# A change to a kernel

A Trainium2 kernel in Tile for eight cores. Each change is traced through the code before it is run; then its result is given, and at the end why.

## The inputs

From the reference program:

~~~python
kernel_name = 'mk_sandwich_d1_jaxref_r4_8dcafb'
~~~

The reference program's inputs, by name, type and shape, before any split over the cores:

~~~text
L0_attn_x: bfloat16 [2, 2048, 256]
L0_attn_norm_w: bfloat16 [256]
L0_attn_in_proj_w: bfloat16 [1024, 256]
L0_attn_conv_w: bfloat16 [512, 4]
L0_attn_conv_b: bfloat16 [512]
L0_attn_x_proj_w: bfloat16 [48, 512]
L0_attn_dt_proj_w: bfloat16 [512, 16]
L0_attn_dt_proj_b: bfloat16 [512]
L0_attn_A_log: bfloat16 [512, 16]
L0_attn_D: bfloat16 [512]
L0_attn_out_proj_w: bfloat16 [256, 512]
L0_ffn_w1_w: bfloat16 [1024, 256]
L0_ffn_w1_s: bfloat16 [1024]
L0_ffn_w2_w: bfloat16 [1024, 256]
L0_ffn_w2_s: bfloat16 [1024]
L0_ffn_h1_w: bfloat16 [1024, 1024]
L0_ffn_h1_s: bfloat16 [1024]
L0_ffn_h2_w: bfloat16 [1024, 1024]
L0_ffn_h2_s: bfloat16 [1024]
L0_ffn_w3_w: bfloat16 [256, 1024]
L0_ffn_w3_s: bfloat16 [256]
~~~

## The kernel

This version passes the check below. Lines that stand in the diff are not repeated here, as marked.

~~~python
import numpy as np
from concourse import mybir
import concourse.bass as bass
F = mybir.dt.float32
B = mybir.dt.bfloat16
AF = mybir.ActivationFunctionType
OP = mybir.AluOpType
G = [list(range(8))]
ALL = ("core_a", "core_b", "hbm")
NCH = 4
W = 64
CT = 8 * W
def input_shard_spec():
    return {
        "L0_attn_A_log": (("core_b", "hbm"), None),
        "L0_ffn_w1_w": (ALL, None),
        "L0_ffn_w1_s": (ALL,),
        "L0_ffn_w2_w": (ALL, None),
        "L0_ffn_w2_s": (ALL,),
        "L0_ffn_h1_w": (ALL, None),
        "L0_ffn_h1_s": (ALL,),
        "L0_ffn_h2_w": (ALL, None),
        "L0_ffn_h2_s": (ALL,),
        "L0_ffn_w3_w": (None, ALL),
    }
def kernel(tc, ins, outs):
    nc = tc.nc
    ins = {k: v[tuple(slice(None) for _ in v.shape)] for k, v in ins.items()}
    x = ins["L0_attn_x"]
    out = outs[0]
    pid = nc.partition_id()
    bat = pid // 4
    prev = (pid + 7) % 8
    bc_dram = [nc.dram_tensor("bc_dram0", [32, 2, 8, W], B), nc.dram_tensor("bc_dram1", [32, 6, 8, W], B)]
    from contextlib import ExitStack
    with ExitStack() as st:
        cst = st.enter_context(tc.sbuf_pool(name="cst", bufs=1))
        psY = st.enter_context(tc.psum_pool(name="psY", bufs=2))
# ... lines 39 to 44 stand in the diff
        def ps1():
            return psS.tile([128, 512], F, name="s1")
        def ps2():
            return psF.tile([128, 2, 512], F, name="f2")
        ident = cst.tile([128, 128], B, name="ident")
        nc.gpsimd.memset(ident[:], 1.0)
        nc.gpsimd.affine_select(out=ident[:], in_=ident[:], compare_op=OP.is_equal, fill=0.0, base=0,
                                pattern=[[-1, 128]], channel_multiplier=1)
        mhalf = cst.tile([128, 8], F, name="mhalf")
        nc.gpsimd.memset(mhalf[:], -0.5)
        ones = cst.tile([1, 512], B, name="ones")
        nc.vector.memset(ones[:], 1.0)
        xt = cst.tile([128, NCH, 256], B, name="xt")
        xh = pre.tile([6, 256], B, name="xh")
        xh2 = pre.tile([18, 256], B, name="xh2")
        wn = pre.tile([128, 8, 256], B, name="wn")
        cw = pre.tile([128, 4, 4], B, name="cw")
        def load_x(eng, b, c0, c1):
            xb = x[b].rearrange("(c r i) e -> i c r e", c=NCH, r=8)
            eng.dma_start(out=xt[b * W:(b + 1) * W, c0:c1, :].unsqueeze(2), in_=xb[:, c0:c1, bass.ds(pid, 1), :])
        def load_halo(eng, b, c):
            off = prev * W + (W - 3) if c == 0 else pid * W + (c * CT - 3)
            s = c * 2 + b if c == 0 else c * 2 + b - 2
            t = xh if c == 0 else xh2
# ... lines 69 to 75 stand in the diff
        msk = pre.tile([6, 1], F, name="msk")
        mtab = np.ones((8, 6, 1), np.float32)
        mtab[0, 0:6] = 0.0
        mdr = nc.inline_tensor(mtab, name="mtab")
        nc.scalar.dma_start(out=msk[:], in_=mdr[bass.ds(pid, 1), :, :].rearrange("a p o -> (a p) o"))
        rows = pre.tile([6, 128], B, name="rows")
        nc.scalar.dma_start(out=rows[4:6, :], in_=ins["L0_attn_norm_w"].rearrange("(o p) -> o p", p=128))
        nc.scalar.dma_start(out=rows[0:4, :], in_=ins["L0_attn_D"].rearrange("(o p) -> o p", p=128))
        cb_row = pre.tile([1, 512], B, name="cb_row")
        nc.scalar.dma_start(out=cb_row[:], in_=ins["L0_attn_conv_b"].unsqueeze(0))
        xpn = pre.tile([48, 512], B, name="xpn")
        nc.sync.dma_start(out=xpn[:], in_=ins["L0_attn_x_proj_w"])
        dwn = pre.tile([128, 4, 16], B, name="dwn")
        nc.sync.dma_start(out=dwn[:], in_=ins["L0_attn_dt_proj_w"].rearrange("(o p) r -> p o r", p=128))
        db_row = pre.tile([1, 512], B, name="db_row")
        nc.sync.dma_start(out=db_row[:], in_=ins["L0_attn_dt_proj_b"].unsqueeze(0))
        al = pre.tile([128, 16], B, name="al")
        nc.sync.dma_start(out=al[:], in_=ins["L0_attn_A_log"])
        for b in range(2):
            load_x(nc.sync, b, 1, 4)
        for c in range(1, NCH):
            for b in range(2):
                load_halo(nc.sync, b, c)
        nc.sync.dma_start(out=wn[:, 4:8, :], in_=ins["L0_attn_in_proj_w"][512:1024, :].rearrange("(o p) i -> p o i", p=128))
        opn = pre.tile([128, 2, 512], B, name="opn")
        nc.sync.dma_start(out=opn[:], in_=ins["L0_attn_out_proj_w"].rearrange("(o p) d -> p o d", p=128))
        fs = pre.tile([6, 128], B, name="fs")
        for k, nm in enumerate(("w1_s", "w2_s", "h1_s", "h2_s")):
            nc.sync.dma_start(out=fs[k:k + 1, :], in_=ins["L0_ffn_" + nm].unsqueeze(0))
        nc.sync.dma_start(out=fs[4:6, :], in_=ins["L0_ffn_w3_s"].rearrange("(o p) -> o p", p=128))
        fw = pre.tile([128, 2, 256], B, name="fw")
        nc.sync.dma_start(out=fw[:, 0, :], in_=ins["L0_ffn_w1_w"])
        nc.sync.dma_start(out=fw[:, 1, :], in_=ins["L0_ffn_w2_w"])
        fh = pre.tile([128, 2, 1024], B, name="fh")
        nc.sync.dma_start(out=fh[:, 0, :], in_=ins["L0_ffn_h1_w"])
        nc.sync.dma_start(out=fh[:, 1, :], in_=ins["L0_ffn_h2_w"])
        f3 = pre.tile([128, 2, 128], B, name="f3")
        nc.sync.dma_start(out=f3[:], in_=ins["L0_ffn_w3_w"].rearrange("(o p) i -> p o i", p=128))
# ... lines 114 to 142 stand in the diff
        for o in range(4):
            nc.tensor.transpose(pb[:, o * 48:(o + 1) * 48], xpn[:, o * 128:(o + 1) * 128], ident[0:48, 0:48])
        nc.scalar.copy(out=xpT[:].rearrange("p a b -> p (a b)"), in_=pb[:, 0:192])
        dwT = pre.tile([16, 4, 128], B, name="dwT")
        p = ps1()
        pb = p[:].bitcast(B)
# ... lines 149 to 191 stand in the diff
            return hT[:, kk, c0:c1, :, t:t + W].rearrange("p c b t -> p (c b) t")
        def conv_mm(dst, o, c0, c1):
            n = 0
            for kk in range(2):
                for t in range(4):
                    nc.tensor.matmul(dst, lhsT=wu[:, kk, o, t * 128:(t + 1) * 128], rhs=hview(kk, c0, c1, t),
                                     start=(n == 0), stop=False)
                    n += 1
            w = (c1 - c0) * 128
            nc.tensor.matmul(dst, lhsT=cb_row[:, o * 128:(o + 1) * 128], rhs=ones[:, :w], start=False, stop=True)
        def dt_mm(dst, o, xdt, w):
            nc.tensor.matmul(dst, lhsT=dwT[:, o, :], rhs=xdt[:, :w], start=True, stop=False)
            nc.tensor.matmul(dst, lhsT=db_row[:, o * 128:(o + 1) * 128], rhs=ones[:, :w], start=False, stop=True)
        rA = [cst.tile([128, 8, 2, 1, W], B, name="rA0"), cst.tile([128, 8, 2, 3, W], B, name="rA1")]
        sA = [pre.tile([128, 8, 2, 1, W], B, name="sA0"), pre.tile([128, 8, 2, 3, W], B, name="sA1")]
        xbc = [cst.tile([32, 128], B, name="xbc0"), cst.tile([32, 384], B, name="xbc1")]
# ... lines 208 to 295 stand in the diff
            fsc = cst.tile([128, 6], F, name="fsc")
# ... lines 297 to 302 stand in the diff
                nc.vector.tensor_scalar(out=fd[:, k, :], in0=ident[:], scalar1=fsc[:, k:k + 1], scalar2=None,
                                        op0=OP.mult)
            srcs = [(fw[:, 0, 0:128], 0), (fw[:, 0, 128:256], 0), (fw[:, 1, 0:128], 1), (fw[:, 1, 128:256], 1)]
            srcs += [(fh[:, 0, k * 128:(k + 1) * 128], 2) for k in range(8)]
            srcs += [(fh[:, 1, k * 128:(k + 1) * 128], 3) for k in range(8)]
            srcs += [(f3[:, 0, :], 4), (f3[:, 1, :], 5)]
            for g in range(0, 22, 4):
                p = ps1()
                m = min(4, 22 - g)
# ... lines 312 to 373 stand in the diff
            nc.vector.bn_aggr(out=m[:], in_=s6[:])
            e = ff.tile([128, 1], F, name="e1")
# ... lines 376 to 430 stand in the diff
                yield
            pq = ps1()
# ... lines 433 to 439 stand in the diff
            nc.vector.scalar_tensor_tensor(out=f[:], in0=pq[:, :256], scalar=r[:], in1=x1[:], op0=OP.mult, op1=OP.add)
# ... lines 441 to 483 stand in the diff
~~~

## The check

Each version is built for the chip and then run in the instruction-level simulator with its race detector on. The run must end, and the outputs must be finite and agree with the reference within bounds. A version can fail by a data race, a semaphore race, a deadlock, NaN or inf, wrong values, a read of memory that it has not written, or a refusal by the build. The simulator fills memory that was never written with NaN and refuses most reads of bytes that still belong to an earlier tile. Tile gives a tile its slot at its first write; tiles of one tag take their slots in the order in which the code first writes them, while other ready work may be reordered; a deadlock over slots is found when the kernel is built.

## Change 1, to the kernel above

~~~diff
--- before.py
+++ after.py
@@ -39,6 +39,7 @@
         psF = st.enter_context(tc.psum_pool(name="psF", bufs=2))
         psS = st.enter_context(tc.psum_pool(name="psS", bufs=2))
         sc = st.enter_context(tc.sbuf_pool(name="sc", bufs=3))
+        st.enter_context(tc.manual_schedule())
         ff = st.enter_context(tc.sbuf_pool(name="ff", bufs=2))
         pre_cm = tc.sbuf_pool(name="pre", bufs=1)
         pre = pre_cm.__enter__()
@@ -69,7 +70,7 @@
             eng.dma_start(out=t[3 * s:3 * s + 3, :], in_=x[b, bass.ds(off, 3), :])
         load_x(nc.sync, 0, 0, 1)
         load_x(nc.scalar, 1, 0, 1)
-        nc.gpsimd.dma_start(out=cw[:], in_=ins["L0_attn_conv_w"].rearrange("(o p) k -> p o k", p=128))
+        nc.scalar.dma_start(out=cw[:], in_=ins["L0_attn_conv_w"].rearrange("(o p) k -> p o k", p=128))
         load_halo(nc.sync, 0, 0)
         load_halo(nc.scalar, 1, 0)
         nc.sync.dma_start(out=wn[:, 0:4, :], in_=ins["L0_attn_in_proj_w"][0:512, :].rearrange("(o p) i -> p o i", p=128))
@@ -114,29 +115,101 @@
         A = cst.tile([128, 16], F, name="A")
         EPS1 = 1e-5
         EPS2 = 1.1920928955078125e-07
+        bg = []
+        busy = [False]
+        def tick():
+            for it in list(bg):
+                try:
+                    next(it)
+                except StopIteration:
+                    bg.remove(it)
+        def drain(it):
+            for _ in it:
+                pass
+        def exchange(dst, src, stream, **kw):
+            while busy[0]:
+                yield
+            busy[0] = True
+            cm = tc.collective(replica_groups=G, shared_outs=[dst], sems=1, stream=stream)
+            cc = cm.__enter__()
+            n = cc.remote_dma_broadcast_einops(dst, src, remote_sem=cc.sems[0], **kw)
+            for _ in range(EXW[0]):
+                yield
+            cc.wait_inc(cc.sems[0], n, acquire=[dst])
+            cm.__exit__(None, None, None)
+            busy[0] = False
+        EXW = [0]
+        mv = pre.tile([128, 5, 2], F, name="mv")
+        nc.gpsimd.memset(mv[:], 1.0)
+        hT = pre.tile([128, 2, NCH, 2, W + 3], B, name="hT")
+        r1 = cst.tile([128, 5], F, name="r1")
+        xn = cst.tile([128, NCH, 256], B, name="xn")
+        def stats(src, np_, col):
+            s6 = ff.tile([128, 6], F, name="s6")
+            nc.vector.bn_stats(out=s6[:np_, :], in_=src)
+            nc.vector.bn_aggr(out=mv[:np_, col, :], in_=s6[:np_, :])
+        rr = pre.tile([128, 5], F, name="rr")
+        rt = pre.tile([128, 5], F, name="rt")
+        def rms_rstd(c0, c1):
+            nc.vector.tensor_scalar(out=rt[:, c0:c1], in0=mv[:, c0:c1, 1], scalar1=1.0 + EPS2, scalar2=EPS1 * EPS2,
+                                    op0=OP.mult, op1=OP.add)
+            nc.gpsimd.tensor_tensor(out=rr[:, c0:c1], in0=rt[:, c0:c1], in1=mhalf[:, c0:c1], op=OP.pow)
+        def normed(src, np_, col):
+            h = ff.tile([128, 256], B, name="hb")
+            nc.vector.tensor_scalar(out=h[:np_, :], in0=src, scalar1=mv[:np_, col, 0:1], scalar2=rr[:np_, col:col + 1],
+                                    op0=OP.subtract, op1=OP.mult)
+            return h
+        def tok_T(c, h):
+            p = ps1()
+            pb = p[:].bitcast(B)
+            for kk in range(2):
+                nc.tensor.transpose(pb[:, kk * 128:(kk + 1) * 128], h[:, kk * 128:(kk + 1) * 128], ident[:])
+            nc.vector.tensor_copy(
+                out=hT[:, :, c, :, 3:],
+                in_=pb[:, 0:256].rearrange("p (k b i) -> p k b i", k=2, b=2))
+        def halo_T(h, np_, c0, c1):
+            p = ps1()
+            pb = p[:].bitcast(B)
+            for kk in range(2):
+                nc.tensor.transpose(pb[:, kk * np_:(kk + 1) * np_], h[:np_, kk * 128:(kk + 1) * 128],
+                                    ident[0:np_, 0:np_])
+            nc.vector.tensor_copy(out=hT[:, :, c0:c1, :, 0:3].rearrange("p k c b t -> p k (c b) t"),
+                                  in_=pb[:, 0:2 * np_].rearrange("p (k s t) -> p k s t", k=2, t=3))
         cols = cst.tile([128, 6], F, name="cols")
+        dg = pre.tile([128, 4, 4, 128], B, name="dg")
+        def mk_dg(o):
+            nc.vector.tensor_tensor(
+                out=dg[:, o, :, :], in0=ident[:].unsqueeze(1).to_broadcast([128, 4, 128]),
+                in1=cw[:, o, :].unsqueeze(2).to_broadcast([128, 4, 128]), op=OP.mult)
+        wu = pre.tile([128, 2, 4, 512], B, name="wu")
+        wz = pre.tile([128, 2, 512], B, name="wz")
+        for o in range(4):
+            mk_dg(o)
         p = ps1()
         pb = p[:].bitcast(B)
         nc.tensor.transpose(pb[:, 0:6], rows[:, :], ident[0:6, 0:6])
         nc.vector.tensor_copy(out=cols[:], in_=pb[:, 0:6])
-        dg = pre.tile([128, 4, 4, 128], B, name="dg")
-        for o in range(4):
-            (nc.vector if o < 2 else nc.gpsimd).tensor_tensor(
-                out=dg[:, o, :, :], in0=ident[:].unsqueeze(1).to_broadcast([128, 4, 128]),
-                in1=cw[:, o, :].unsqueeze(2).to_broadcast([128, 4, 128]), op=OP.mult)
-        wu = pre.tile([128, 2, 4, 512], B, name="wu")
-        wz = pre.tile([128, 2, 512], B, name="wz")
-        for kk in range(2):
-            for q in range(2):
+        stats(xt[:, 0, :], 128, 1)
+        stats(xh[:, :], 6, 0)
+        rms_rstd(0, 2)
+        nc.vector.tensor_tensor(out=rr[0:6, 0:1], in0=rr[0:6, 0:1], in1=msk[:, :], op=OP.mult)
+        h0 = normed(xt[:, 0, :], 128, 1)
+        hh0 = normed(xh[:, :], 6, 0)
+        for q in range(2):
+            for kk in range(2):
                 p = ps2()
                 for o in range(2):
                     nc.tensor.matmul(p[:, o, :], lhsT=wn[:, q * 2 + o, kk * 128:(kk + 1) * 128],
                                      rhs=dg[:, q * 2 + o, :, :].rearrange("p a b -> p (a b)"), start=True, stop=True)
-                if q == 0:
-                    nc.scalar.activation(out=wu[:, kk, 0:2, :], in_=p[:], func=AF.Copy, scale=cols[:, 4 + kk:5 + kk])
+                if kk == 0:
+                    nc.scalar.activation(out=wu[:, kk, q * 2:q * 2 + 2, :], in_=p[:], func=AF.Copy,
+                                         scale=cols[:, 4 + kk:5 + kk])
                 else:
-                    nc.vector.tensor_scalar(out=wu[:, kk, 2:4, :], in0=p[:], scalar1=cols[:, 4 + kk:5 + kk],
+                    nc.vector.tensor_scalar(out=wu[:, kk, q * 2:q * 2 + 2, :], in0=p[:], scalar1=cols[:, 4 + kk:5 + kk],
                                             scalar2=None, op0=OP.mult)
+            if q == 0:
+                tok_T(0, h0)
+                halo_T(hh0, 6, 0, 1)
         xpT = pre.tile([128, 4, 48], B, name="xpT")
         p = ps1()
         pb = p[:].bitcast(B)
@@ -149,43 +222,6 @@
         for o in range(4):
             nc.tensor.transpose(pb[0:16, o * 128:(o + 1) * 128], dwn[:, o, :], ident[:])
         nc.scalar.copy(out=dwT[:].rearrange("p a b -> p (a b)"), in_=pb[0:16, 0:512])
-        mv = pre.tile([128, 5, 2], F, name="mv")
-        hT = pre.tile([128, 2, NCH, 2, W + 3], B, name="hT")
-        r1 = cst.tile([128, 5], F, name="r1")
-        xn = cst.tile([128, NCH, 256], B, name="xn")
-        def ln_in(src, np_, col, mask, dst):
-            s6 = ff.tile([128, 6], F, name="s6")
-            nc.vector.bn_stats(out=s6[:np_, :], in_=src)
-            nc.vector.bn_aggr(out=mv[:np_, col, :], in_=s6[:np_, :])
-            t0 = ff.tile([128, 1], F, name="t0")
-            nc.vector.tensor_scalar(out=t0[:np_], in0=mv[:np_, col, 1:2], scalar1=1.0 + EPS2, scalar2=EPS1 * EPS2,
-                                    op0=OP.mult, op1=OP.add)
-            rr = ff.tile([128, 1], F, name="rr")
-            nc.gpsimd.tensor_tensor(out=rr[:np_], in0=t0[:np_], in1=mhalf[:np_, 0:1], op=OP.pow)
-            if mask is not None:
-                nc.vector.tensor_tensor(out=rr[:np_], in0=rr[:np_], in1=mask, op=OP.mult)
-            nc.vector.tensor_scalar(out=dst, in0=src, scalar1=mv[:np_, col, 0:1], scalar2=rr[:np_],
-                                    op0=OP.subtract, op1=OP.mult)
-        def tok_T(c):
-            h = ff.tile([128, 256], B, name="hb")
-            ln_in(xt[:, c, :], 128, c, None, h[:])
-            p = ps1()
-            pb = p[:].bitcast(B)
-            for kk in range(2):
-                nc.tensor.transpose(pb[:, kk * 128:(kk + 1) * 128], h[:, kk * 128:(kk + 1) * 128], ident[:])
-            nc.vector.tensor_copy(
-                out=hT[:, :, c, :, 3:],
-                in_=pb[:, 0:256].rearrange("p (k b i) -> p k b i", k=2, b=2))
-        def halo_T(xh_, np_, mask, c0, c1, tag):
-            hh = ff.tile([24, 256], B, name="hh")
-            ln_in(xh_, np_, 4, mask, hh[:np_, :])
-            p = ps1()
-            pb = p[:].bitcast(B)
-            for kk in range(2):
-                nc.tensor.transpose(pb[:, kk * np_:(kk + 1) * np_], hh[:np_, kk * 128:(kk + 1) * 128],
-                                    ident[0:np_, 0:np_])
-            nc.vector.tensor_copy(out=hT[:, :, c0:c1, :, 0:3].rearrange("p k c b t -> p k (c b) t"),
-                                  in_=pb[:, 0:2 * np_].rearrange("p (k s t) -> p k s t", k=2, t=3))
         uc = cst.tile([128, 4, NCH, 128], B, name="uc")
         sz = cst.tile([128, 4, NCH, 128], B, name="sz")
         def hview(kk, c0, c1, t):
@@ -208,88 +244,93 @@
         def pre_main(part):
             c0, c1 = (0, 1) if part == 0 else (1, 4)
             w = (c1 - c0) * 128
-            nch = c1 - c0
             def run(mm, fin):
                 if part == 0:
                     p = ps1()
                     v = p[:].rearrange("p (o n) -> p o n", o=4)
                     for o in range(4):
                         mm(v[:, o, :], o)
+                    yield
                     fin(v, 0, 4)
                 else:
                     for q in range(2):
                         p = ps2()
                         for o in range(2):
                             mm(p[:, o, :w], q * 2 + o)
+                            yield
+                        yield
                         fin(p[:, :, :w], q * 2, q * 2 + 2)
-            run(lambda d, o: conv_mm(d, o, c0, c1),
-                lambda v, o0, o1: nc.scalar.activation(
-                    out=uc[:, o0:o1, c0:c1, :].rearrange("p o c n -> p o (c n)"), in_=v, func=AF.Silu))
+            yield from run(lambda d, o: conv_mm(d, o, c0, c1),
+                           lambda v, o0, o1: nc.scalar.activation(
+                               out=uc[:, o0:o1, c0:c1, :].rearrange("p o c n -> p o (c n)"), in_=v, func=AF.Silu))
+            yield
             xdt = pre.tile([16, w], B, name="xdt%d" % part)
-            p = ps1()
+            pd = ps1()
             for o in range(4):
-                nc.tensor.matmul(p[0:16, :w], lhsT=xpT[:, o, 0:16],
+                nc.tensor.matmul(pd[0:16, :w], lhsT=xpT[:, o, 0:16],
                                  rhs=uc[:, o, c0:c1, :].rearrange("p c n -> p (c n)"), start=(o == 0), stop=(o == 3))
-            nc.vector.tensor_copy(out=xdt[:], in_=p[0:16, :w])
-            p = ps1()
+            pc = ps1()
             for o in range(4):
-                nc.tensor.matmul(p[0:32, :w], lhsT=xpT[:, o, 16:48],
+                nc.tensor.matmul(pc[0:32, :w], lhsT=xpT[:, o, 16:48],
                                  rhs=uc[:, o, c0:c1, :].rearrange("p c n -> p (c n)"), start=(o == 0), stop=(o == 3))
-            nc.vector.tensor_copy(out=xbc[part][:], in_=p[0:32, :w])
-            with tc.collective(replica_groups=G, shared_outs=[bc_dram[part][:]], sems=1, stream="bc") as cc:
-                n = cc.remote_dma_broadcast_einops(bc_dram[part][:], xbc[part][:].rearrange("p (s i) -> p s i", i=W),
-                                                   remote_sem=cc.sems[0], repeat="R n s i -> S n s R i")
-                cc.wait_inc(cc.sems[0], n, acquire=[bc_dram[part][:]])
+            yield
+            nc.vector.tensor_copy(out=xdt[:], in_=pd[0:16, :w])
+            nc.vector.tensor_copy(out=xbc[part][:], in_=pc[0:32, :w])
             sv = sA[part][:].rearrange("p (b o) q c i -> p q o c b i", b=2)
+            yield from exchange(bc_dram[part][:], xbc[part][:].rearrange("p (s i) -> p s i", i=W), "bc",
+                                repeat="R n s i -> S n s R i")
             def fin_dt(v, o0, o1):
                 for o in range(o0, o1):
                     ov = sv[:, 0, o, :, :, :]
                     nc.scalar.activation(out=ov, in_=v[:, o - o0, :].rearrange("p (c b i) -> p c b i", b=2, i=W),
                                          func=AF.Softplus)
-                    nc.vector.tensor_tensor(out=sv[:, 1, o, :, :, :], in0=ov,
-                                            in1=uc[:, o, c0:c1, :].rearrange("p c (b i) -> p c b i", b=2), op=OP.mult)
-            run(lambda d, o: dt_mm(d, o, xdt, w), fin_dt)
-            with tc.collective(replica_groups=G, shared_outs=[rA[part][:]], sems=1, stream="a2a") as cc:
-                n = cc.remote_dma_broadcast_einops(rA[part][:].rearrange("p r q c i -> p r (q c i)"),
-                                                   sA[part][:].rearrange("p r q c i -> p r (q c i)"),
-                                                   remote_sem=cc.sems[0], rearrange="R p S f -> S p R f")
-                cc.wait_inc(cc.sems[0], n, acquire=[rA[part][:]])
+                    (nc.vector if part == 0 else nc.gpsimd).tensor_tensor(
+                        out=sv[:, 1, o, :, :, :], in0=ov,
+                        in1=uc[:, o, c0:c1, :].rearrange("p c (b i) -> p c b i", b=2), op=OP.mult)
+            yield from run(lambda d, o: dt_mm(d, o, xdt, w), fin_dt)
+            yield from exchange(rA[part][:].rearrange("p r q c i -> p r (q c i)"),
+                                sA[part][:].rearrange("p r q c i -> p r (q c i)"), "a2a",
+                                rearrange="R p S f -> S p R f")
+        opT = cst.tile([128, 4, 256], B, name="opT")
+        ucd = cst.tile([128, 4, NCH, 128], B, name="ucd")
         def z_part():
             for kk in range(2):
                 p = ps1()
                 for o in range(4):
                     nc.tensor.matmul(p[:, o * 128:(o + 1) * 128], lhsT=wn[:, 4 + o, kk * 128:(kk + 1) * 128],
                                      rhs=ident[:], start=True, stop=True)
+                yield
                 nc.scalar.activation(out=wz[:, kk, :], in_=p[:], func=AF.Copy, scale=cols[:, 4 + kk:5 + kk])
             for q in range(2):
+                yield
                 p = ps2()
                 for o in range(2):
                     for kk in range(2):
                         nc.tensor.matmul(p[:, o, :], lhsT=wz[:, kk, (q * 2 + o) * 128:(q * 2 + o + 1) * 128],
                                          rhs=hview(kk, 0, 4, 3), start=(kk == 0), stop=(kk == 1))
+                yield
                 nc.scalar.activation(out=sz[:, q * 2:q * 2 + 2, :, :].rearrange("p o c n -> p o (c n)"), in_=p[:],
                                      func=AF.Silu)
-        opT = cst.tile([128, 4, 256], B, name="opT")
-        ucd = cst.tile([128, 4, NCH, 128], B, name="ucd")
-        def out_w():
+        def misc():
             p = ps1()
             pb = p[:].bitcast(B)
             for d in range(4):
                 for o in range(2):
                     nc.tensor.transpose(pb[:, d * 256 + o * 128: d * 256 + (o + 1) * 128],
                                         opn[:, o, d * 128:(d + 1) * 128], ident[:])
+            yield
             nc.scalar.copy(out=opT[:].rearrange("p a b -> p (a b)"), in_=pb[:, :])
-        def skip_path():
+            t = pre.tile([128, 4], F, name="t4")
+            nc.vector.tensor_scalar(out=t[:], in0=mv[:, 1:5, 1], scalar1=EPS1, scalar2=None, op0=OP.add)
+            nc.gpsimd.tensor_tensor(out=r1[:, 0:4], in0=t[:], in1=mhalf[:, 0:4], op=OP.pow)
             for o in range(4):
+                yield
                 nc.vector.scalar_tensor_tensor(out=ucd[:, o, :, :], in0=uc[:, o, :, :], scalar=cols[:, o:o + 1],
                                                in1=sz[:, o, :, :], op0=OP.mult, op1=OP.mult)
             for c in range(NCH):
-                nc.gpsimd.tensor_scalar(out=xn[:, c, :], in0=xt[:, c, :], scalar1=mv[:, c, 0:1],
+                yield
+                nc.vector.tensor_scalar(out=xn[:, c, :], in0=xt[:, c, :], scalar1=mv[:, c + 1, 0:1],
                                         scalar2=r1[:, c:c + 1], op0=OP.subtract, op1=OP.mult)
-        def xn_scale():
-            t = pre.tile([128, 4], F, name="t4")
-            nc.vector.tensor_scalar(out=t[:], in0=mv[:, 0:4, 1], scalar1=EPS1, scalar2=None, op0=OP.add)
-            nc.gpsimd.tensor_tensor(out=r1[:, 0:4], in0=t[:], in1=mhalf[:, 0:4], op=OP.pow)
         fT = cst.tile([128, 22, 128], B, name="fT")
         wA = []
         def ffn_weights():
@@ -297,6 +338,7 @@
             p = ps1()
             pb = p[:].bitcast(B)
             nc.tensor.transpose(pb[:, 0:6], fs[:, :], ident[0:6, 0:6])
+            yield
             nc.vector.tensor_copy(out=fsc[:], in_=pb[:, 0:6])
             fd = pre.tile([128, 6, 128], B, name="fd")
             for k in range(6):
@@ -312,62 +354,90 @@
                 for k in range(m):
                     s, d = srcs[g + k]
                     nc.tensor.matmul(p[:, k * 128:(k + 1) * 128], lhsT=s, rhs=fd[:, d, :], start=True, stop=True)
+                yield
                 nc.scalar.copy(out=fT[:, g:g + m, :].rearrange("p a b -> p (a b)"), in_=p[:, 0:m * 128])
+        def ffn_gather():
             pre_cm.__exit__(None, None, None)
             late = st.enter_context(tc.sbuf_pool(name="late", bufs=1))
             for i, (lo, hi) in enumerate(((0, 4), (4, 12), (12, 20), (20, 22))):
                 t = late.tile([128, 8, hi - lo, 128], B, name="wA%d" % i)
-                with tc.collective(replica_groups=G, shared_outs=[t[:]], sems=1, stream="w") as cc:
-                    n = cc.remote_dma_broadcast_einops(
-                        t[:].rearrange("p r a b -> p r (a b)"), fT[:, lo:hi, :].rearrange("p a b -> p (a b)"),
-                        remote_sem=cc.sems[0], repeat="R p f -> S p R f")
-                    cc.wait_inc(cc.sems[0], n, acquire=[t[:]])
                 wA.append(t)
+            for i, (lo, hi) in enumerate(((0, 4), (4, 12), (12, 20), (20, 22))):
+                yield from exchange(wA[i][:].rearrange("p r a b -> p r (a b)"),
+                                    fT[:, lo:hi, :].rearrange("p a b -> p (a b)"), "w", repeat="R p f -> S p R f")
+                yield
         state = cst.tile([128, 16], F, name="state")
-        nc.vector.memset(state[:], 0.0)
+        nc.gpsimd.memset(state[:], 0.0)
         yr = [None] * NCH
         yps = [None] * NCH
-        def scan_group(c, g):
-            part, cc_ = (0, 0) if c == 0 else (1, c - 1)
-            nch = 1 if c == 0 else 3
-            bb = sc.tile([128, 4, 8, W], B, name="bb")
-            cb = sc.tile([128, 4, 8, W], B, name="cb")
-            for t, q in ((bb, 0), (cb, 1)):
-                src = bc_dram[part][q * 16 + g * 4:q * 16 + g * 4 + 4, bass.ds(bat + 2 * cc_, 1), :, :]
-                nc.sync.dma_start(out=t[:].rearrange("p n r i -> p n (r i)"),
-                                  in_=src.rearrange("n s r i -> n (s r i)").unsqueeze(0).to_broadcast([128, 4, CT]))
-            da = sc.tile([128, 4, 8, W], F, name="da", bufs=4)
-            for k in range(4):
-                nc.scalar.activation(out=da[:, k, :, :], in_=rA[part][:, :, 0, cc_, :], func=AF.Exp,
-                                     scale=A[:, g * 4 + k:g * 4 + k + 1])
-            db = sc.tile([128, 4, 8, W], B, name="db")
-            eng = nc.gpsimd if g == 3 else nc.vector
-            eng.tensor_tensor(out=db[:], in0=bb[:],
-                              in1=rA[part][:, :, 1, cc_, :].unsqueeze(1).to_broadcast([128, 4, 8, W]), op=OP.mult)
-            hs = sc.tile([128, 4, CT], B, name="hs")
-            for k in range(4):
-                nc.vector.tensor_tensor_scan(
-                    out=hs[:, k, :], data0=da[:, k, :, :].rearrange("p r i -> p (r i)"),
-                    data1=db[:, k, :, :].rearrange("p r i -> p (r i)"),
-                    initial=state[:, g * 4 + k:g * 4 + k + 1], op0=OP.mult, op1=OP.add)
-            if c < NCH - 1:
-                nc.vector.tensor_copy(out=state[:, g * 4:g * 4 + 4], in_=hs[:, :, CT - 1])
-            hc = sc.tile([128, 4, CT], B, name="hc")
-            nc.gpsimd.tensor_tensor(out=hc[:], in0=hs[:], in1=cb[:].rearrange("p n r i -> p n (r i)"), op=OP.mult)
-            if g == 0:
+        NG = NCH * 4
+        bbt, cbt, dbt, hst = {}, {}, {}, {}
+        dat, hct = {}, {}
+        def loc(c):
+            return (0, 0) if c == 0 else (1, c - 1)
+        def load_bc(s):
+            if s >= NG:
+                return
+            c, g = divmod(s, 4)
+            part, k = loc(c)
+            for d, q, nm in ((bbt, 0, "bb"), (cbt, 1, "cb")):
+                t = sc.tile([128, 4, CT], B, name=nm)
+                src = bc_dram[part][q * 16 + g * 4:q * 16 + g * 4 + 4, bass.ds(bat + 2 * k, 1), :, :]
+                nc.sync.dma_start(out=t[:], in_=src.rearrange("n s r i -> n (s r i)").unsqueeze(0)
+                                  .to_broadcast([128, 4, CT]))
+                d[s] = t
+        def rview(c, q):
+            part, k = loc(c)
+            return rA[part][:, :, q, k, :]
+        def emit_exp(q):
+            if q >= NG * 4:
+                return
+            c, n = divmod(q, 16)
+            t = sc.tile([128, 8, W], F, name="da", bufs=8)
+            nc.scalar.activation(out=t[:], in_=rview(c, 0), func=AF.Exp, scale=A[:, n:n + 1])
+            dat[q] = t
+        def on_pool(s):
+            return s % 5 == 2
+        def emit_db(s, k):
+            if s >= NG:
+                return
+            c, g = divmod(s, 4)
+            if k == 0:
+                dbt[s] = sc.tile([128, 4, 8, W], B, name="db", bufs=2)
+            bv = bbt[s][:].rearrange("p n (r i) -> p n r i", r=8)
+            if on_pool(s):
+                nc.gpsimd.tensor_tensor(out=dbt[s][:, k, :, :], in0=bv[:, k, :, :], in1=rview(c, 1), op=OP.mult)
+            elif k == 1:
+                nc.vector.tensor_tensor(out=dbt[s][:], in0=bv,
+                                        in1=rview(c, 1).unsqueeze(1).to_broadcast([128, 4, 8, W]), op=OP.mult)
+        def emit_scan(q):
+            s, k = divmod(q, 4)
+            c, g = divmod(s, 4)
+            n = g * 4 + k
+            if k == 0:
+                hst[s] = sc.tile([128, 4, CT], B, name="hs", bufs=2)
+            nc.vector.tensor_tensor_scan(
+                out=hst[s][:, k, :], data0=dat.pop(q)[:].rearrange("p r i -> p (r i)"),
+                data1=dbt[s][:, k, :, :].rearrange("p r i -> p (r i)"),
+                initial=state[:, n:n + 1], op0=OP.mult, op1=OP.add)
+        def emit_hc(q):
+            s, k = divmod(q, 4)
+            c, g = divmod(s, 4)
+            t = sc.tile([128, CT], B, name="hc", bufs=6)
+            nc.gpsimd.tensor_tensor(out=t[:], in0=hst[s][:, k, :], in1=cbt[s][:, k, :], op=OP.mult)
+            hct[q] = t
+            if k == 3 and c < NCH - 1:
+                nc.gpsimd.tensor_copy(out=state[:, g * 4:g * 4 + 4], in_=hst[s][:, :, CT - 1])
+        def emit_ysum(q):
+            if q < 0:
+                return
+            c, n = divmod(q, 16)
+            if n == 0:
                 yps[c] = psY.tile([128, CT], F, name="yps")
-            for k in range(4):
-                nc.tensor.matmul(yps[c][:], lhsT=ident[:], rhs=hc[:, k, :], start=(g == 0 and k == 0),
-                                 stop=(g == 3 and k == 3))
-        def send_y(c):
-            ys = ff.tile([128, 8, W], B, name="ys")
-            nc.scalar.copy(out=ys[:].rearrange("p r i -> p (r i)"), in_=yps[c][:])
-            r = ff.tile([128, 8, W], B, name="yr")
-            with tc.collective(replica_groups=G, shared_outs=[r[:]], sems=1, stream="y") as cc:
-                n = cc.remote_dma_broadcast_einops(r[:], ys[:], remote_sem=cc.sems[0], rearrange="R p S f -> S p R f")
-                cc.wait_inc(cc.sems[0], n, acquire=[r[:]])
-            yr[c] = r
-        def ln_stats(src):
+            nc.tensor.matmul(yps[c][:], lhsT=ident[:], rhs=hct.pop(q)[:], start=(n == 0), stop=(n == 15))
+            if n == 15:
+                bg.insert(0, post(c))
+        def rstd(src):
             s6 = ff.tile([128, 6], F, name="s6")
             m = ff.tile([128, 2], F, name="m2")
             nc.vector.bn_stats(out=s6[:], in_=src)
@@ -376,55 +446,71 @@
             nc.vector.tensor_scalar(out=e[:], in0=m[:, 1:2], scalar1=EPS1, scalar2=None, op0=OP.add)
             r = ff.tile([128, 1], F, name="rs")
             nc.gpsimd.tensor_tensor(out=r[:], in0=e[:], in1=mhalf[:, 0:1], op=OP.pow)
+            yield
+            yield
             return m, r
         def post(c):
+            ys = ff.tile([128, 8, W], B, name="ys")
+            nc.scalar.copy(out=ys[:].rearrange("p r i -> p (r i)"), in_=yps[c][:])
+            yield
+            yrt = ff.tile([128, 8, W], B, name="yr")
+            yield from exchange(yrt[:], ys[:], "y", rearrange="R p S f -> S p R f")
+            yield
             g = ff.tile([128, 4, 2, W], B, name="g")
             nc.vector.tensor_tensor(out=g[:].rearrange("p o b i -> p b o i"),
-                                    in0=yr[c][:].rearrange("p (b o) i -> p b o i", b=2),
+                                    in0=yrt[:].rearrange("p (b o) i -> p b o i", b=2),
                                     in1=sz[:, :, c, :].rearrange("p o (b i) -> p b o i", b=2), op=OP.mult)
-            po = psS.tile([128, 512], F, name="s1")
+            po = ps1()
             nc.tensor.matmul(po[:, :256], lhsT=ident[:], rhs=xn[:, c, :], start=True, stop=False)
             for o in range(4):
                 nc.tensor.matmul(po[:, :256], lhsT=ucd[:, o, c, :], rhs=opT[:, o, :], start=False, stop=False)
             for o in range(4):
                 nc.tensor.matmul(po[:, :256], lhsT=g[:, o, :, :].rearrange("p b i -> p (b i)"), rhs=opT[:, o, :],
                                  start=False, stop=(o == 3))
-            m1, ra = ln_stats(po[:, :256])
+            yield
+            m1, ra = yield from rstd(po[:, :256])
             x1 = ff.tile([128, 256], F, name="x1")
             nc.vector.scalar_tensor_tensor(out=x1[:], in0=po[:, :256], scalar=ra[:], in1=xt[:, c, :],
                                            op0=OP.mult, op1=OP.add)
             k1 = ff.tile([128, 1], F, name="k1")
             nc.vector.tensor_tensor(out=k1[:], in0=m1[:, 0:1], in1=ra[:], op=OP.mult)
-            m, r = ln_stats(x1[:])
+            m, r = yield from rstd(x1[:])
             hb = ff.tile([128, 256], B, name="hb")
             nc.vector.tensor_scalar(out=hb[:], in0=x1[:], scalar1=m[:, 0:1], scalar2=r[:], op0=OP.subtract, op1=OP.mult)
-            yield
             pt_ = ps1()
             pb_ = pt_[:].bitcast(B)
             for kk in range(2):
                 nc.tensor.transpose(pb_[:, kk * 128:(kk + 1) * 128], hb[:, kk * 128:(kk + 1) * 128], ident[:])
+            yield
             hbT = ff.tile([128, 2, 128], B, name="hbT")
             nc.vector.tensor_copy(out=hbT[:].rearrange("p a b -> p (a b)"), in_=pb_[:, 0:256])
+            while "w" not in ready:
+                yield
             w12, wh1, wh2, w3 = wA
             p1 = psF.tile([128, 8, 128], F, name="f2")
             p2 = psF.tile([128, 8, 128], F, name="f2")
             for o in range(8):
                 for kk in range(2):
                     nc.tensor.matmul(p1[:, o, :], lhsT=w12[:, o, kk, :], rhs=hbT[:, kk, :], start=(kk == 0), stop=(kk == 1))
+            yield
             for o in range(8):
                 for kk in range(2):
                     nc.tensor.matmul(p2[:, o, :], lhsT=w12[:, o, 2 + kk, :], rhs=hbT[:, kk, :], start=(kk == 0), stop=(kk == 1))
             a1 = ff.tile([128, 8, 128], B, name="a1")
             nc.scalar.activation(out=a1[:], in_=p1[:], func=AF.Silu)
+            yield
+            yield
             nc.vector.tensor_tensor(out=a1[:], in0=a1[:], in1=p2[:], op=OP.mult)
             prev_a = a1
-            yield
             for wgt in (wh1, wh2):
                 ph = psF.tile([128, 8, 128], F, name="f2")
                 for o in range(8):
                     for kk in range(8):
                         nc.tensor.matmul(ph[:, o, :], lhsT=wgt[:, o, kk, :], rhs=prev_a[:, kk, :],
                                          start=(kk == 0), stop=(kk == 7))
+                    if o in (2, 5):
+                        yield
+                yield
                 a2 = ff.tile([128, 8, 128], B, name="a2")
                 nc.scalar.activation(out=a2[:], in_=ph[:], func=AF.Gelu)
                 prev_a = a2
@@ -433,7 +519,8 @@
             for kk in range(8):
                 nc.tensor.matmul(pq[:, :256], lhsT=prev_a[:, kk, :], rhs=w3[:, kk, :, :].rearrange("p a b -> p (a b)"),
                                  start=(kk == 0), stop=(kk == 7))
-            m, r = ln_stats(pq[:, :256])
+            yield
+            m, r = yield from rstd(pq[:, :256])
             k2 = ff.tile([128, 1], F, name="k2")
             nc.vector.scalar_tensor_tensor(out=k2[:], in0=m[:, 0:1], scalar=r[:], in1=k1[:], op0=OP.mult, op1=OP.add)
             f = ff.tile([128, 256], F, name="fo")
@@ -441,43 +528,62 @@
             ob = ff.tile([128, 256], B, name="ob")
             nc.vector.tensor_scalar(out=ob[:], in0=f[:], scalar1=k2[:], scalar2=None, op0=OP.subtract)
             og = ff.tile([128, 8, 256], B, name="og")
-            with tc.collective(replica_groups=G, shared_outs=[og[:]], sems=1, stream="o") as cc:
-                n = cc.remote_dma_broadcast_einops(og[:], ob[:], remote_sem=cc.sems[0], repeat="R p f -> S p R f")
-                cc.wait_inc(cc.sems[0], n, acquire=[og[:]])
+            yield from exchange(og[:], ob[:], "o", repeat="R p f -> S p R f")
             for b in range(2):
-                (nc.sync if b == 0 else nc.scalar).dma_start(
+                nc.sync.dma_start(
                     out=out[b, c * CT:(c + 1) * CT, :].rearrange("(r i) e -> i r e", r=8),
                     in_=og[b * W:(b + 1) * W, :, :])
-            yield
-        def step(it):
-            if it is not None:
-                next(it, None)
-        tok_T(0)
-        halo_T(xh[0:6, :], 6, msk[0:6, :], 0, 1, 0)
-        pre_main(0)
+        def rest_norms():
+            for c in range(1, NCH):
+                stats(xt[:, c, :], 128, c + 1)
+                yield
+            stats(xh2[:, :], 18, 0)
+            rms_rstd(0, 5)
+            yield
+            yield
+            for c in range(1, NCH):
+                tok_T(c, normed(xt[:, c, :], 128, c + 1))
+                yield
+            halo_T(normed(xh2[:, :], 18, 0), 18, 1, 4)
+        def background():
+            yield from rest_norms()
+            yield from pre_main(1)
+            ready["pre"] = True
+            yield from z_part()
+            yield from misc()
+            yield from ffn_weights()
+            yield from ffn_gather()
+            ready["w"] = True
+        ready = {}
+        drain(pre_main(0))
         nc.scalar.activation(out=A[:], in_=al[:], func=AF.Exp)
         nc.vector.tensor_scalar(out=A[:], in0=A[:], scalar1=-1.0, scalar2=None, op0=OP.mult)
-        scan_group(0, 0)
-        for c in range(1, NCH):
-            tok_T(c)
-        scan_group(0, 1)
-        halo_T(xh2[:, :], 18, None, 1, 4, 1)
-        pre_main(1)
-        z_part()
-        out_w()
-        xn_scale()
-        skip_path()
-        scan_group(0, 2)
-        ffn_weights()
-        scan_group(0, 3)
-        send_y(0)
-        for c in range(1, NCH):
-            it = post(c - 1)
-            for g in range(4):
-                scan_group(c, g)
-                step(it)
-            send_y(c)
-            for _ in it:
-                pass
-        for _ in post(NCH - 1):
-            pass
+        EXW[0] = 2
+        bg.append(background())
+        LAG = 3
+        load_bc(0)
+        load_bc(1)
+        for q in range(4):
+            emit_exp(q)
+            emit_db(0, q)
+        for q in range(NG * 4):
+            s, k = divmod(q, 4)
+            if k == 0:
+                load_bc(s + 2)
+            emit_exp(q + 4)
+            emit_scan(q)
+            emit_hc(q)
+            emit_db(s + 1, k)
+            emit_ysum(q - LAG)
+            tick()
+            if q < 10:
+                tick()
+                tick()
+            elif q == 10:
+                while "pre" not in ready:
+                    tick()
+        for q in range(NG * 4 - LAG, NG * 4):
+            emit_ysum(q)
+        EXW[0] = 0
+        while bg:
+            tick()
~~~

### Trace

1. The diff, hunk by hunk.
 - `tc.manual_schedule()` is entered; instructions are then presumably kept in emitted order.
 - The `cw` load moves from the gpsimd to the scalar queue.
 - The setup is rewritten: `mv` has five columns (column 0 halo, 1 to 4 chunks), `rr`/`rt` become single `pre` tiles, `hb` serves the halo too, `wu` is filled q-first, and `exchange`, `bg`, `tick` and `drain` appear.
 - `pre_main`, `z_part`, `misc`, `ffn_weights` and `ffn_gather` become generators with yields; tags `s1` (2 slots) and `f2` (2 slots).
 - The scan is split per state: `da` bufs=8, `db` 2, `hs` 2, `hc` 6, `bb`/`cb` 3.
 - `post` is a generator with many yields and runs beside other posts. The driver interleaves all of this with `tick()`.

2. Setup columns. Does any reader take a wrong `mv` column? `stats(xt[:, 0, :], 128, 1)` and `normed(..., 1)` agree; the rest use `c + 1`; `t4` takes `mv[:, 1:5, 1]` and `xn` uses `mv[:, c + 1, 0:1]` with `r1[:, c:c + 1]`. The halo uses column 0 with partitions 0 to 5, then 0 to 17. Unwritten partitions read by `rms_rstd` hold 1.0 from the memset. The mask multiplies `rr[0:6, 0:1]` before `hh0`, and `rms_rstd(0, 5)` rewrites `rr` only after that. Values are consistent.

3. Engine legality. The new gpsimd operands (`rt`, `mhalf`, `hst`, `cbt`, `sv`, `state`) are SBUF, so the Trainium skill's rule that GpSimd has no PSUM access is kept. `nc.vector.scalar_tensor_tensor` in `post` reads one PSUM tensor, `po` or `pq`.

4. Tick counts for the background. T1 to T3: stats of chunks 1 to 3. T4: `rms_rstd`; T5 idle. T6 to T8: `tok_T`. T9: `halo_T` and the first convolution matmuls. Conv parts end at T15. T16: `pd`, `pc`. T17: copies and the `bc` exchange starts; with `EXW[0] = 2` its wait is emitted at T19. The dt part runs T19 to T25; the `a2a` exchange starts at T25 and its wait comes at T27, where `ready["pre"]` is set.

5. Is `bc_dram[1]` read before it arrives? `load_bc(s + 2)` first asks for s=4 at q=8. For q=0..7 three ticks each run, 24 in all, and the wait was emitted at T19. `rA[1]` is first read by `emit_exp(16)` at q=12, after T27. Both closed.

6. Scan slots. `da` has at most five live of 8. `cb` at k=0 of s holds s, s+1, s+2, and group s-1's last readers were already emitted: three of three. `db` has two, `hs` two, `hc` four of 6. `yps` is read by the `ys` copy in the tick right after its last matmul. None of these waits on a later instruction.

7. Background from T27. z part to T33, `misc` T33 to T42, `ffn_weights` T42 to T49, first `w` exchange at T49. From q=10 there is one tick per q, so T = q + 21.

8. `post(0)` is inserted by `emit_ysum(15)` at q=18, T39. T39 `ys`; exchange T40 to T42; T43 `g` and `po` (`xn[:, 0]` was emitted at T39, `ucd` by T38); T46 `x1`; T48 `pt_`; T49 `hbT`, then it loops in `while "w" not in ready`. Its `po` holds one `s1` slot T43 to T46 while the background cycles one `s1` tile at a time, each read before the next is written. With slots taken from a free pool, two suffice.

9. The `w` exchanges: ex0 T49 to T51, ex1 T52 to T54, ex2 T55 to T57. `post(1)` is inserted at q=34, T55, at the head of `bg`. It emits `ys` at T55, finds `busy[0]` true at T56 and T57, takes it at T58, releases it at T60. Then ex3 runs T60 to T62, and `ready["w"]` is set at T63. No holder of `busy` waits on another generator, so the Python loop itself goes on.

10. `post(0)` resumes at T64: p1 matmuls. T65: p2 matmuls and the Silu that reads p1. T66 idle. T67: `nc.vector.tensor_tensor(... in1=p2[:] ...)`, then `ph` with o=0..2. T68: o=3..5. T69: o=6, 7. T70: Gelu reads `ph`, and the next `ph` starts.

11. `post(1)`: T61 `po`; T64 `x1`; T66 `hb`, `pt_`; T67 `hbT`, `"w"` is ready, p1 matmuls; T68 p2 matmuls, then Silu.

12. Can three `f2` tiles be live at once? `psF` has bufs=2. Within a tick `post(1)` runs ahead of `post(0)`. At T67 `post(1)` writes its p1 in the slot that `post(0)`'s p1 gave up after its Silu; then `post(0)` reads its p2 and its `ph` takes that slot. At T68 `post(1)` first writes its p2. The slots hold `post(1)`'s p1, whose reader `nc.scalar.activation(out=a1[:], in_=p1[:], func=AF.Silu)` is emitted after the p2 matmuls, and `post(0)`'s `ph`, whose Gelu comes at T70.

13. Could `ph` be released in time? Its Gelu needs the matmuls o=3..7, emitted at T68 and T69, behind `post(1)`'s p2 matmuls on TensorE. The Trainium skill's TensorE page states that MATMULs stay in program order, with only LDWEIGHTS pulled ahead. So p2 waits for the Gelu, the Gelu for o=3..7, and those for p2. `post(1)`'s Silu could move ahead only if ScalarE's order were free; in emitted order it stands behind p2, and that tile's slot is the only other exit.

14. Sensitivity to a miscounted tick. `ph` tiles of `post(0)` follow each other without a gap from T67 to T73, so any p1 of `post(1)` from about T66 to T72 puts its p2 beside a live `ph`. A shift of one tick does not remove the cycle.

15. Other places, briefly. `pre` is closed at T49, after the last printed reads of `mv`, `wn`, `fw`, `fh` and `f3`; `fT` is in `cst`. `ff` tags with two slots hold `x1` and `k1` of at most two posts up to T68.

16. The reads of remote data and the scan slots hold. The fault met is the third `f2` tile at T68, a fixed consequence of the emission order if the manual schedule keeps it. Were the scheduler still free to move `post(0)`'s matmuls ahead, the cycle would dissolve; that is the remaining doubt. The forecast is a deadlock over PSUM slots, found at the build.

Verdict before the run: it deadlocks (chance of passing: 17 in 100).

### Result

The version deadlocked.

~~~text
concourse.bass_interp.DeadlockException: Deadlock detected!
Tile x1_1545 (needed by I-1546, InstTensorScalarPtr from kernel.py::473) is waiting for a slot of tag 'x1' (without tag= or offset=, a tile's tag is its name) of pool 'ff' (bufs=2); all of that tag's slots are held by x1_1027, x1_795.
Tile s1_1557 (needed by I-1558, InstMatmult from kernel.py::520) is waiting for a slot of tag 's1' (without tag= or offset=, a tile's tag is its name) of pool 'psS' (bufs=2); all of that tag's slots are held by s1_1447, s1_1481.
If the tiles on a line above must be live at the same time, raise bufs= for their tag or give some of them another tag.
Core 0, ins I-1548, InstTensorTensor from kernel.py::476 deadlocked waiting for instruction I-1546, InstTensorScalarPtr from kernel.py::473 to start in instruction I-1548
Core 0, ins I-1551, InstBNStats from kernel.py::443 deadlocked waiting for instruction I-1546, InstTensorScalarPtr from kernel.py::473 to complete in instruction I-1551
Core 0, ins I-1551, InstBNStats from kernel.py::443 deadlocked waiting for instruction I-1548, InstTensorTensor from kernel.py::476 to start in instruction I-1551
Core 0, ins I-1552, InstBNStatsAggregate from kernel.py::444 deadlocked waiting for instruction I-1551, InstBNStats from kernel.py::443 to complete in instruction I-1552
Core 0, ins I-1554, InstTensorScalarPtr from kernel.py::446 deadlocked waiting for instruction I-1552, InstBNStatsAggregate from kernel.py::444 to complete in instruction I-1554
Core 0, ins I-1556, InstTensorTensor from kernel.py::448 deadlocked waiting for instruction I-1554, InstTensorScalarPtr from kernel.py::446 to complete in instruction I-1556
Core 0, ins I-1559, InstMatmult from kernel.py::520 deadlocked waiting for instruction I-1558, InstMatmult from kernel.py::520 to start in instruction I-1559
Core 0, ins I-1560, InstMatmult from kernel.py::520 deadlocked waiting for instruction I-1559, InstMatmult from kernel.py::520 to start in instruction I-1560
[cut]
~~~

## Trying a fix

In `post`, the first message line is chunk 2's `x1` write (I-1546); slots x1_795 and x1_1027 belong to chunks 0 and 1. Recounting with the retained `yield` after each `a2`: chunk 2 starts at T71, writes `po` at T75 and `x1` at T78. Chunk 0 writes `pq` at T75 and reads `x1` for `f` only later in T78, behind I-1546 on VectorE: a cycle. The second line is chunk 1's `pq`; chunk 2's `po` (s1_1447) and chunk 0's `pq` (s1_1481) hold `s1`, both awaiting that VectorE stream, so `s1` is a consequence. The change's finer yields overlap three posts. `k1` has the same span and would block next at I-1548, since chunk 0's `k2` follows. Three slots for both preserve the interleaving.

~~~diff
--- before.py
+++ after.py
@@ -470,8 +470,8 @@
             yield
             m1, ra = yield from rstd(po[:, :256])
-            x1 = ff.tile([128, 256], F, name="x1")
+            x1 = ff.tile([128, 256], F, name="x1", bufs=3)
             nc.vector.scalar_tensor_tensor(out=x1[:], in0=po[:, :256], scalar=ra[:], in1=xt[:, c, :],
                                            op0=OP.mult, op1=OP.add)
-            k1 = ff.tile([128, 1], F, name="k1")
+            k1 = ff.tile([128, 1], F, name="k1", bufs=3)
             nc.vector.tensor_tensor(out=k1[:], in0=m1[:, 0:1], in1=ra[:], op=OP.mult)
             m, r = yield from rstd(x1[:])
~~~

Chunk 2's `x1` and `k1` take third slots, its read frees `po`, and chunk 1's `pq` follows. Chunk 3 writes `x1` at T90, after chunks 0 and 1 ended theirs at T78 and T81. The other `ff` tags and `s1` fit two slots. About 1 KiB more per partition is small beside roughly 170 KiB counted. A race or wrong value in the rewritten exchanges, which the build failure would have hidden, is the remaining risk. Chance of passing: 84 in 100.

The patched version passed the check.

The run confirms that third slots for `x1` and `k1` clear the deadlock in the check; the patched version was not run on a chip. The patch cures the fault for the check and gives up no overlap and no part of the change, only about 1 KiB per partition in `ff`. The two changed lines were tried together, so the need for the `k1` slot rests on the recount, not on a run of its own.

## Why change 1 failed

The rule that decides the case: under `tc.manual_schedule()` VectorE issues its instructions in the emitted order, so when every slot of the tag has its freeing read behind the waiting write on that queue, none is ever freed. Before the change, `for _ in it:` with `pass` finished each post before the next began, so `x1` and `k1` of at most one post were live and two slots were enough.

On a chip. The build stops while the instructions are being ordered, so no program exists and nothing reaches a chip.

The trace in hindsight. The outcome was foreseen from a wrong cause: steps 12 to 14 and 16 blame a third `f2` tile at T68, while the message lists only `x1` and `s1`.

Step 13 is false: "in emitted order it stands behind p2". The Silu is on ScalarE and the `p2` matmuls are on TensorE; the Silu needs only `p1`, so it runs and frees that slot.

Step 10 is false: "T70: Gelu reads `ph`, and the next `ph` starts". A `yield` follows `a2`, so the next `ph` starts at T71. Step 14's "without a gap from T67 to T73" falls with it: the Gelus come at T70 and T74.

Step 14 is also false in "A shift of one tick does not remove the cycle": there is no cycle on `f2` to remove.

Step 16 is false: "The fault met is the third `f2` tile at T68". It is `x1` at T78, a tile of the SBUF pool `ff`, so "a deadlock over PSUM slots" fits only the `s1` wait that follows from it.

Step 15 counted `x1` and `k1` only "up to T68", ten ticks short. The patched version leaves `psF` at two slots and the order of the posts as it was, and passes, which bears out that `f2` was not the fault.

To carry over. When generators are interleaved under a fixed emission order, list for each tag the ticks of first write and last read over every instance to the end of the run, and compare the number live with its slots. Where a write must wait for a slot, check whether the freeing read stands behind that write, either on the same engine's queue or through something that the read needs; a reader on another engine that needs nothing from behind the write may still run.
